# Token embedding, self-attention, then shared and routed expert layers

A Trainium2 kernel in raw Bass, and a series of changes to it. Each change is traced through the code, then its result is given.

Six blocks of 96 patch tokens are normalised, projected and normalised again, then joined with class and text tokens into `h`. Attention runs over four groups of four sequences: TensorE does products and transposes, ScalarE copies PSUM and takes the exponential, the Vector engine does statistics, rotation and softmax, and Pool does roots and sine products. Nine row tiles of the result are normalised into `hx`, routed, and scattered to `slots_d`; a shared expert and 25 slot tiles then go through hidden layers whose weights Pool splits into a ring of buffers. Each engine runs its own program, and counting semaphores such as `a_sin`, `a_rope`, `f_normed` and `y_ready` order them. `flat_tiles_after` of 1, 2, 3 and 4 gives tiles 0–1, 2–3, 4–5 and 6–8.

## The inputs

The reference program's inputs, by name, type and shape:

~~~text
x: float32 [16, 3, 96, 96]
txt: float32 [16, 32, 256]
L0_tok_cls_token: float32 [1, 1, 256]
L0_tok_cls_pos_embedding: float32 [1, 1, 256]
L0_tok_ln1_g: float32 [768]
L0_tok_ln1_b: float32 [768]
L0_tok_W: float32 [768, 256]
L0_tok_bias: float32 [256]
L0_tok_ln2_g: float32 [256]
L0_tok_ln2_b: float32 [256]
L0_attn_wq: float32 [256, 256]
L0_attn_wk: float32 [256, 256]
L0_attn_wv: float32 [256, 256]
L0_ffn_shared_up: float32 [1, 256, 1024]
L0_ffn_shared_down: float32 [1, 1024, 256]
L0_ffn_routed_up: float32 [8, 256, 1024]
L0_ffn_routed_down: float32 [8, 1024, 256]
L0_ffn_router_w: float32 [256, 8]
~~~

## The kernel

This version passes the check below. Parts that the changes do not touch are left out, as marked.

~~~python
from contextlib import ExitStack
import concourse.bass as bass
from concourse import mybir
F32 = mybir.dt.float32
F32R = mybir.dt.float32r
I32 = mybir.dt.int32
U32 = mybir.dt.uint32
ALU = mybir.AluOpType
ACT = mybir.ActivationFunctionType
AX = mybir.AxisListType
P = 128
NB, NPATCH, NTXT, D, F, NE = 16, 36, 32, 256, 1024, 8
SEQ = 1 + NPATCH + NTXT
T = NB * SEQ
PATCH = 768
EPS = 1e-5
KD = D // P
KF = F // P
TOK = 96
NTOK = NB * NPATCH // TOK
KP = PATCH // P
GB = 4
NG = NB // GB
GT = GB * SEQ
QSCALE = 1.0 / 16.0
NT = -(-T // P)
TPAD = NT * P
ROWS = [min(P, T - P * i) for i in range(NT)]
NBUF_FLAT = 3
LAG = 3
SG = 3
NSG = NT // SG
SN = SG * P
TILES = (2 * T - NE) // P + NE
XW = D + 5
C_TOK, C_EXP, C_GATE = D, D + 1, D + 3
CAP = -(-T // P)
RING = 3
EW = 2 * KD * F
UPW = KD * F
NX = NE + 1
S_VALID, S_RANK, S_THR, S_TILE = 0, NT, NT + NE, NT + NE + CAP
S_TOK = S_TILE + TILES
S_ONE = S_TOK + NT + 1
NSMALL = S_ONE + NE
def fusion_layer(nc, patches, txt, cls_token, cls_pos, ln1_gb, tok_w, tok_bias, ln2_g, ln2_b,
# ... lines 47 to 50 left out
    def sb(name, shape, dt=F32, where=ctx, side="left"):
        return where.enter_context(nc.sbuf_tensor(name, shape, dt, side=side))
    def sem(name):
        return ctx.enter_context(nc.semaphore(name))
    img_d = nc.dram_tensor("img_tokens", [NB * NPATCH, D], F32).ap()
    h2_d = nc.dram_tensor("h_after_attention", [T, D], F32).ap()
    slots_d = nc.dram_tensor("slots", [TILES * P, XW], F32).ap()
    with ctx:
# ... lines 59 to 91 left out
        ring0 = early.enter_context(nc.sbuf_tensor("ring0", [P, 2 * EW], F32))
        n = KP * D
        tw = ring0[:, 0:n].rearrange("p (k d) -> p k d", k=KP)
        pe = ring0[0:TOK, n:n + NTOK * D].rearrange("p (i d) -> p i d", i=NTOK)
        n += NTOK * D
        wqk = ring0[:, n:n + 2 * KD * D].rearrange("p (w k d) -> p w k d", w=2, k=KD)
        n += 2 * KD * D
        wvs = ring0[:, n:n + KD * D].rearrange("p (k d) -> p k d", k=KD)
        xp = sb("xp", [TOK, NTOK, PATCH], where=early)
        lngb = sb("lngb", [P, 2, KP], where=early)
        xT = sb("xT", [P, 2, KP, TOK], where=early)
        tt = sb("tt", [TOK, 3, D], where=early)
        vecs = sb("vecs", [TOK, 3, D], where=early)
        tst = sb("tst", [TOK, 2 * NTOK, 12], where=early)
        tmv = sb("tmv", [TOK, 2 * NTOK, 2], where=early)
        trs = sb("trs", [TOK, 2 * NTOK], where=early)
        clsr = sb("clsr", [1, 3, D], where=early)
        wqk2 = sb("wqk2", [P, 2, 2, KD, D], F32R, where=early)
        wv2 = sb("wv2", [P, 2, KD, D], F32R, where=early)
        rope = sb("rope", [P, 2, SEQ], where=early)
        h = sb("h", [SEQ, NB, D], where=early)
        hn = sb("hn", [SEQ, GB, D], where=early)
        ast = sb("ast", [SEQ, NG, GB, 6], where=early)
        amv = sb("amv", [SEQ, NG, GB, 2], where=early)
        ars = sb("ars", [SEQ, NG, GB], where=early)
        anb = sb("anb", [SEQ, NG, GB], where=early)
        hT = sb("hT", [P, 2, 2, KD, GT], F32R, where=early)
        qks = sb("qks", [P, 2, 2, GT], where=early)
        qsin = sb("qsin", [P, 2, 2, GT], where=early)
        qk = sb("qk", [P, 2, 2, GT], where=early)
        sc = sb("sc", [SEQ, GB, SEQ], where=early)
        pr = sb("pr", [SEQ, GB, SEQ], where=early)
        asm = sb("asm", [SEQ, 3, GB], where=early)
        prT = sb("prT", [SEQ, GB, SEQ], where=early)
        vv = xp[0:SEQ, 0:3, :].rearrange("p n w -> p (n w)")[:, 0:2 * GB * D].rearrange(
            "p (u b d) -> p u b d", u=2, b=GB)
# ... lines 128 to 137 left out
        ps = ctx.enter_context(nc.psum_tensor("ps", [P, 8, 512], F32))
# ... lines 139 to 178 left out
        needs = [-(-(P * i + ROWS[i]) // GT) for i in range(NT)]
        def flat_tiles_after(g):
            return [i for i in range(NT) if needs[i] == g]
        flat_bank = [2 + i % 2 if needs[i] < NG - 1 else 4 + 2 * (i % 2) for i in range(NT)]
# ... lines 183 to 189 left out
            with eng.Fori(0, pairs) as i:
                for c in range(2):
                    step(2 * i + (3 + c), (3 + c) % 2)
            for s in range(3 + 2 * pairs, TILES + 1):
                step(s, s % 2, x=s + 2 < TILES, up=s + 1 < TILES, tr=s < TILES)
        @block.sync
        def _(sp):
            for i in range(NTOK):
                sp.dma_start(xp[:, i, :], patches[TOK * i:TOK * (i + 1), :]).then_inc(patches_in[i], 16)
            for n, v in enumerate((tok_bias, ln2_g, ln2_b)):
                sp.dma_start(vecs[:, n, :], v.partition_broadcast(TOK)).then_inc(tok_vec_in, 16)
            sp.dma_start(clsr[:, 0, :], cls_token).then_inc(cls_in, 16)
            sp.dma_start(clsr[:, 1, :], cls_pos).then_inc(cls_in, 16)
            sp.dma_start(pe[:, :, :], c_pe).then_inc(pe_in, 16)
            sp.dma_start(h[1 + NPATCH:SEQ, :, :], txt.rearrange("b s d -> s b d")).then_inc(text_in, 16)
            for n, w in enumerate((wq, wk)):
                sp.dma_start(wqk[:, n, :, :], w.rearrange("(k p) d -> p k d", p=P)).then_inc(attn_w_in, 16)
            sp.dma_start(wvs[:, :, :], wv.rearrange("(k p) d -> p k d", p=P)).then_inc(attn_w_in, 16)
            sp.dma_start(rope[:, :, :], c_rope).then_inc(rope_in, 16)
            sp.dma_start(small[:, :], c_small).then_inc(consts_in, 16)
            sp.dma_start(rw[:, :, :], router_w.rearrange("(k p) e -> p k e", p=P)).then_inc(router_in, 16)
            sp.wait_ge(cls_ready, 1)
            sp.dma_start(h[0:1, :, :], clsr[0:1, 2:3, :].to_broadcast([1, NB, D])).then_inc(text_in, 16)
            g = 0
            for i in range(NTOK):
                sp.wait_ge(t_done, i + 1)
                sp.dma_start(img_d[TOK * i:TOK * (i + 1), :], tt[:, i % 3, :]).then_inc(img_out[i], 16)
                while g < NG and NPATCH * GB * (g + 1) <= TOK * (i + 1):
                    for j in range(i + 1):
                        sp.wait_ge(img_out[j], 16)
                    sp.dma_start(h[1:1 + NPATCH, GB * g:GB * (g + 1), :],
                                 img_d[NPATCH * GB * g:NPATCH * GB * (g + 1), :].rearrange("(b s) d -> s b d", s=NPATCH)
                                 ).then_inc(h_in[g], 16)
                    g += 1
            sp.wait_ge(empty_row, 1)
            sp.dma_start(slots_d.rearrange("(t p) w -> p t w", p=P),
                         gact[:, 0:1, 0:XW].to_broadcast([P, TILES, XW])).then_inc(slots_init, 16)
            sp.dma_start(out[T:T + P, :], gact[:, 0, 0:D]).then_inc(slots_init, 16)
            for g in range(NG):
                sp.wait_ge(a_h2, g + 1)
                sp.dma_start(h2_d[GT * g:GT * (g + 1), :].rearrange("(b s) d -> s b d", s=SEQ),
                             h[:, GB * g:GB * (g + 1), :]).then_inc(h2_out[g], 16)
                sp.wait_ge(h2_out[g], 16)
                for i in flat_tiles_after(g + 1):
                    if i >= NBUF_FLAT:
                        sp.wait_ge(f_base, i - NBUF_FLAT + 1)
                        sp.wait_ge(f_normed, i - NBUF_FLAT + 1)
                    n = i % NBUF_FLAT
                    sp.dma_start(h2f[0:ROWS[i], n, :], h2_d[P * i:P * i + ROWS[i], :]).then_inc(f_in[n], 16)
            for q in range(NSG - 1):
                sp.wait_ge(s_base, SG * (q + 1))
                sp.dma_start(out[SN * q:SN * (q + 1), :].rearrange("(i p) d -> p i d", p=P),
                             base[:, SG * q:SG * (q + 1), :]).then_inc(base_out, 16)
            sp.wait_ge(slots_out, 16 * 2 * NT)
            for t in range(2):
                sp.dma_start(xg[:, t, :], slots_d[P * t:P * (t + 1), :]).then_inc(x_in[t], 16)
            with sp.Fori(0, (TILES - 3) // 2) as i:
                for c in range(2):
                    sp.wait_ge(x_tr, 2 * i + (1 + c))
                    sp.wait_ge(x_meta, 2 * i + (1 + c))
                    sp.dma_start(xg[:, c, :], slots_d[bass.ds(2 * P * i + P * (2 + c), P), :]).then_inc(x_in[c], 16)
            t = TILES - 1
            sp.wait_ge(x_tr, t - 1)
            sp.wait_ge(x_meta, t - 1)
            sp.dma_start(xg[:, t % 2, :], slots_d[P * t:P * (t + 1), :]).then_inc(x_in[t % 2], 16)
            sp.wait_ge(y_out, 16 * TILES)
        @block.gpsimd
        def _(pool):
            link_count = [0]
            def link(ins):
                link_count[0] += 1
                ins.then_inc(s_pool, 1)
                pool.wait_ge(s_pool, link_count[0])
            def load_weights(n):
                if n < 2 * NX:
                    if n >= 2:
                        pool.wait_ge(w_free, n - 1)
                    pool.dma_start(stage[:, n % 2, :], (w_up, w_dn)[n % 2][n // 2, :, :]).then_inc(w_in[n % 2], 16)
            def tiles_before(x):
                return pool.value_load(tend_int[0:1, x - 1:x], min_val=0, max_val=TILES)
# ... lines 270 to 274 left out
            def turn_done(x):
                pool.wait_ge(w_free, 2 * x + 2)
                pool.sem_inc(w_ready, 4)
            def prepare_half(x, part):
                if x > RING and part == 0:
                    pool.wait_ge(ffn_done, tiles_before(x - RING) + 1)
                    pool.sem_inc(slot_free, 1)
                elif x == RING and part == 0:
                    pool.wait_ge(ffn_done, 1)
                split(x, part, 0, UPW).then_inc(w_free, 1)
                if part == 1:
                    turn_done(x)
                load_weights(2 * x + part + 2)
            link(nc.gpsimd.memset(half_neg[:, :], -0.5))
            pool.sem_inc(half_ready, 1)
            nc.gpsimd.memset(hT_n[:, :, :, T:TPAD].bitcast(F32), 0.0).then_inc(pads, 1)
            def root(o, i, n, done):
                nc.gpsimd.tensor_tensor(o, i, half_neg[0:n, 0:o.shape[-1]], ALU.pow).then_inc(done, 1)
            def attention_root(g):
                pool.wait_ge(a_stats, g + 1)
                root(ars[:, g, :], amv[:, g, :, 1], SEQ, a_rstd)
            for k in range(NTOK + 4):
                if k < NTOK:
                    pool.wait_ge(t_stats, k + 1)
                    root(trs[:, k:k + 1], tmv[:, k, 1:2], TOK, t_rstd)
                if k == NTOK + 3:
                    attention_root(1)
                i = k - 4
                if 0 <= i < NTOK:
                    pool.wait_ge(t_norm2, i + 1)
                    o = tt[:, i % 3, :]
                    link(nc.gpsimd.tensor_tensor(o, o, vecs[:, 1, :], ALU.mult))
                    nc.gpsimd.tensor_tensor(o, o, pe[:, i, :], ALU.add).then_inc(t_done, 1)
                if k == NTOK + 1:
                    attention_root(0)
                i = k - 3
                if 0 <= i < NTOK:
                    pool.wait_ge(t_stats2, i + 1)
                    root(trs[:, NTOK + i:NTOK + i + 1], tmv[:, NTOK + i, 1:2], TOK, t_rstd2)
                if k == 3:
                    pool.wait_ge(tok_vec_in, 48)
                    pool.wait_ge(pe_in, 16)
                    link(nc.gpsimd.tensor_tensor(pe[:, :, :], pe[:, :, :],
                                                 vecs[:, 2:3, :].to_broadcast([TOK, NTOK, D]), ALU.add))
                    pool.wait_ge(cls_in, 32)
                    nc.gpsimd.tensor_tensor(clsr[:, 2, :], clsr[:, 0, :], clsr[:, 1, :], ALU.add).then_inc(cls_ready, 1)
                if k in (1, 2):
                    load_weights(k - 1)
            def attention_sin(g):
                if g == 0:
                    pool.wait_ge(rope_in, 16)
                if g >= 1:
                    pool.wait_ge(a_rope, g)
                for n in (1, 0):
                    pool.wait_ge(a_qks, 2 * g + 2 - n)
                    last = nc.gpsimd.tensor_tensor(
                        qsin[:, n, :, :].rearrange("p w (b s) -> p (w b) s", b=GB),
                        qks[:, n, :, :].rearrange("p w (b s) -> p (w b) s", b=GB),
                        rope[:, 1:2, :].to_broadcast([P, 2 * GB, SEQ]), ALU.mult)
                    last.then_inc(a_sin, 1)
            def flat_roots(g):
                for i in flat_tiles_after(g):
                    pool.wait_ge(f_stats, i + 1)
                    root(rs2[0:ROWS[i], i:i + 1], mv2[0:ROWS[i], i, 1:2], ROWS[i], f_rstd)
            def flat_bases(g):
                for i in flat_tiles_after(g):
                    pool.wait_ge(f_normed, i + 1)
                    r = ROWS[i]
                    nc.gpsimd.tensor_tensor(base[0:r, i, :], h2f[0:r, i % NBUF_FLAT, :], hx[0:r, i, 0:D],
                                            ALU.add).then_inc(f_base, 1)
            def shared_piece(n):
                part = n // 2
                last = split(0, part, UPW // 2 * (n % 2), UPW // 2 * (n % 2 + 1))
                if n % 2:
                    last.then_inc(w_free, 1)
                    if n == 3:
                        turn_done(0)
                    load_weights(part + 2)
            attention_root(2)
            attention_sin(0)
            pool.wait_ge(a_w, 1)
            pool.wait_ge(t_mm, NTOK)
            shared_piece(0)
            attention_root(3)
            for g in range(NG):
                if g + 1 < NG:
                    attention_sin(g + 1)
                if g < 3:
                    shared_piece(g + 1)
                flat_roots(g)
                flat_bases(g)
            pool.wait_ge(a_h2, NG)
            for g in range(NG):
                pool.wait_ge(h2_out[g], 16)
            split(1, 0, 0, UPW // 2)
            flat_roots(NG)
            split(1, 0, UPW // 2, UPW).then_inc(w_free, 1)
            load_weights(4)
            flat_bases(NG)
            prepare_half(1, 1)
            pool.wait_ge(slots_init, 32)
            pool.wait_ge(r_slots, 1)
            for i in range(NT):
                for k in range(2):
                    pool.indirect_dma_start(
                        slots_d, bass.IndirectOffsetOnAxis(ap=slot_i[0:ROWS[i], k, i:i + 1].bitcast(U32), axis=0),
                        hx[0:ROWS[i], i, :], None).then_inc(slots_out, 16)
            for x in range(2, NX):
                for part in range(2):
                    prepare_half(x, part)
            pool.wait_ge(base_out, 16 * (NSG + 1))
            pool.wait_ge(r_additions, 1)
            for t in range(TILES):
                if t >= 1:
                    pool.wait_ge(y_out, pool.value_load(additions[0:1, t:t + 1], min_val=16, max_val=16 * TILES))
                    pool.sem_inc(rows_free, 1)
                pool.wait_ge(y_ready, t + 1)
                pool.indirect_dma_start(out, bass.IndirectOffsetOnAxis(ap=dest[:, t:t + 1].bitcast(U32), axis=0),
                                        y_all[:, t, :], None, compute_op=ALU.add).then_inc(y_out, 16)
        @block.scalar
        def _(act):
            act.dma_start(mats[:, :, :], c_mats).then_inc(first_in, 16)
            act.dma_start(lngb[:, :, :], ln1_gb).then_inc(first_in, 16)
            act.dma_start(tw[:, :, :], tok_w.rearrange("(k p) d -> p k d", p=P)).then_inc(tok_w_in, 16)
            act.wait_ge(half_ready, 1)
            nc.scalar.activation(warm[:, :], half_neg[:, 0:1], ACT.Identity)
            act.wait_ge(first_in, 32)
            for i in range(NTOK):
                act.wait_ge(t_tr, i + 1)
                if i >= 2:
                    act.wait_ge(t_mm, i - 1)
                for c in range(KP):
                    last = nc.scalar.activation(xT[:, i % 2, c, :],
                                                ps[:, 2 * (i % 2) + c // 3, TOK * (c % 3):TOK * (c % 3 + 1)],
                                                ACT.Identity, bias=lngb[:, 1, c:c + 1], scale=lngb[:, 0, c:c + 1])
                last.then_inc(t_aff, 1)
            def attention_norm(g):
                act.wait_ge(a_rstd, g + 1)
                act.wait_ge(a_norm_in, g + 1)
                if g >= 1:
                    act.wait_ge(a_tr, g)
                for b in range(GB):
                    last = nc.scalar.activation(hn[:, b, :], h[:, GB * g + b, :], ACT.Identity,
                                                bias=anb[:, g, b:b + 1], scale=ars[:, g, b:b + 1])
                last.then_inc(a_normed, 1)
            def attention_copy(g):
                act.wait_ge(a_tr, g + 1)
                if g >= 2:
                    act.wait_ge(a_v, g - 1)
                nc.scalar.activation(hT[:, g % 2, 0, :, :], ps[:, 0:2, 0:GT], ACT.Copy).then_inc(a_hT, 1)
            def attention_halves(g):
                act.wait_ge(a_qk, g + 1)
                if g >= 1:
                    act.wait_ge(a_sin, 2 * g)
                    act.wait_ge(a_rope, g)
                for n in (1, 0):
                    nc.scalar.activation(qks[:, n, :, :], ps[:, 2 + 2 * n:4 + 2 * n, 0:GT], ACT.Copy).then_inc(a_qks, 1)
            def attention_values(g):
                act.wait_ge(a_v, g + 1)
                if g >= 2:
                    act.wait_ge(a_pv, g - 1)
                nc.scalar.activation(vv[:, g % 2, :, :].rearrange("p (a b) d -> p a (b d)", a=2),
                                     ps[0:SEQ, 6:8, :], ACT.Copy).then_inc(a_vs, 1)
            def attention_exp(g):
                act.wait_ge(a_sub, g + 1)
                if g >= 1:
                    act.wait_ge(a_pT, g)
                nc.scalar.activation(pr[:, :, :], sc[:, :, :], ACT.Exp, scale=QSCALE).then_inc(a_exp, 1)
            def flat_high(tiles):
                for i in tiles:
                    act.wait_ge(f_tr, i + 1)
                    nc.scalar.activation(hT_n[:, 0, :, P * i:P * i + ROWS[i]],
                                         ps[:, flat_bank[i], 0:KD * P].rearrange("p (k t) -> p k t", k=KD)[:, :, 0:ROWS[i]],
                                         ACT.Copy).then_inc(f_hi, 1)
            attention_norm(0)
            attention_copy(0)
            attention_norm(1)
            attention_halves(0)
            attention_values(0)
            attention_copy(1)
            attention_norm(2)
            for g in range(NG):
                attention_exp(g)
                if g == NG - 1:
                    flat_high(flat_tiles_after(g - 1))
                if g + 1 < NG:
                    attention_halves(g + 1)
                if g + 2 < NG:
                    attention_copy(g + 2)
                if g + 1 < NG:
                    flat_high(flat_tiles_after(g - 1))
                    attention_values(g + 1)
                if g + 3 < NG:
                    attention_norm(g + 3)
            def shared_act(n0, n1):
                for n in range(n0, n1):
                    act.wait_ge(s_up, n + 1)
                    if n >= 2:
                        act.wait_ge(s_lo, n - 1)
                    nc.scalar.activation(gact[:, n % 2, :], ps[:, up_bank[n % 2], 0:SN], ACT.Gelu).then_inc(s_act, 1)
            act.wait_ge(slots_init, 32)
            def logits_copy(q):
                act.wait_ge(l_turned, q + 1)
                nc.scalar.activation(lturn[:, SN * q:SN * (q + 1)], ps[0:NE, 7, 0:SN], ACT.Copy).then_inc(l_taken, 1)
            shared_act(0, 5)
            flat_high(flat_tiles_after(NG - 1))
            logits_copy(0)
            shared_act(5, 6)
# ... lines 483 to 523 left out
        def _(te):
            def transpose(o, i, n):
                return nc.tensor.transpose(o, i, ident[0:n, 0:n])
            def ring_place(turn):
                return nc.s_assert_within(turn % 4, 0, RING - 1,
                                          skip_runtime_bounds_check_because="eplace is made of a place in the ring")
# ... lines 530 to 538 left out
            def tok_product(i):
# ... lines 540 to 542 left out
                for c in range(KP):
                    last = nc.tensor.matmul(ps[0:TOK, 4 + i % 2, 0:D], xT[:, i % 2, c, :], tw[:, c, :],
                                            start=c == 0, stop=c == KP - 1)
                last.then_inc(t_mm, 1)
            tok_transposes(0)
            te.wait_ge(tok_w_in, 16)
# ... lines 549 to 552 left out
            def attention_transposes(g):
                te.wait_ge(a_normed, g + 1)
                if g >= 1:
                    te.wait_ge(a_low, g)
                if g >= 3:
                    te.wait_ge(a_h2, g - 2)
                for b in range(GB):
                    for c in range(KD):
                        last = transpose(ps[:, c, SEQ * b:SEQ * (b + 1)], hn[:, b, P * c:P * (c + 1)], SEQ)
                last.then_inc(a_tr, 1)
            def attention_qk(g):
                te.wait_ge(a_low, g + 1)
                if g == 0:
                    te.wait_ge(a_w, 1)
                    te.wait_ge(t_stats2, NTOK)
                else:
# ... lines 569 to 574 left out
                last.then_inc(a_qk, 1)
            def attention_v(g):
                if g >= 1:
                    te.wait_ge(a_sub, g)
                    te.wait_ge(a_pTs, g)
                for b in (2, 3, 0, 1):
                    last = split_product(ps[0:SEQ, 6 + b // 2, D * (b % 2):D * (b % 2 + 1)],
                                         [([hT[:, g % 2, v, c, SEQ * b:SEQ * (b + 1)] for v in range(2)],
                                           [wv2[:, v, c, :] for v in range(2)]) for c in range(KD)])
                last.then_inc(a_v, 1)
            def attention_scores(g):
                te.wait_ge(a_rope, g + 1)
                te.wait_ge(a_vs, g + 1)
                for b in range(GB):
                    for c in range(KD):
                        last = nc.tensor.matmul(ps[0:SEQ, 7, SEQ * b:SEQ * (b + 1)], qk[:, c, 0, SEQ * b:SEQ * (b + 1)],
                                                qk[:, c, 1, SEQ * b:SEQ * (b + 1)], start=c == 0, stop=c == KD - 1)
                last.then_inc(a_scores, 1)
            def attention_probs(g):
                te.wait_ge(a_exp, g + 1)
                for b in range(GB):
                    last = transpose(ps[0:SEQ, 6, SEQ * b:SEQ * (b + 1)], pr[:, b, :], SEQ)
                last.then_inc(a_pT, 1)
            def attention_out(g):
                te.wait_ge(a_pTs, g + 1)
                te.wait_ge(a_low, min(g + 3, NG))
                for b in range(GB):
                    last = nc.tensor.matmul(ps[0:SEQ, b // 2, D * (b % 2):D * (b % 2 + 1)], prT[:, b, :],
                                            vv[:, g % 2, b, :], start=True, stop=True)
                last.then_inc(a_pv, 1)
            def flat_transposes(tiles):
                for i in tiles:
                    te.wait_ge(f_normed, i + 1)
                    if flat_bank[i] >= 2:
                        te.wait_ge(a_qks, 2 * NG)
                    if flat_bank[i] == 6:
                        te.wait_ge(a_pTs, NG)
                    if i >= 2:
                        te.wait_ge(f_lo, i - 1)
                    for c in range(KD):
                        last = transpose(ps[:, flat_bank[i], P * c:P * c + ROWS[i]],
                                         hx[0:ROWS[i], i, P * c:P * (c + 1)], ROWS[i])
                    last.then_inc(f_tr, 1)
# ... lines 618 to 637 left out
            def router(q):
# ... lines 639 to 643 left out
                split_product(ps[0:NE, 7, 0:SN],
                              [([rws[:, v, c, :] for v in range(2)],
                                [hT_n[:, v, c, SN * q:SN * (q + 1)] for v in range(2)])
                               for c in range(KD)]).then_inc(l_turned, 1)
            def router_turn():
                te.wait_ge(l_taken, NSG)
# ... lines 650 to 677 left out
            def shared_steps(n0, n1):
                for n in range(n0, n1):
                    shared_up(n, n + 1)
                    shared_down(n - LAG, n - LAG + 1)
            attention_transposes(0)
            attention_qk(0)
            attention_v(0)
            attention_transposes(1)
            attention_scores(0)
            for g in range(NG - 1):
                attention_qk(g + 1)
                attention_probs(g)
                if g + 2 < NG:
                    attention_transposes(g + 2)
                flat_transposes(flat_tiles_after(g - 1))
                attention_v(g + 1)
                attention_out(g)
                attention_scores(g + 1)
            flat_transposes(flat_tiles_after(NG - 2))
            attention_probs(NG - 1)
            te.wait_ge(w_ready, 4)
            te.wait_ge(f_lo, len([i for i in range(NT) if needs[i] < NG - 1]))
            shared_up(0, 1)
            attention_out(NG - 1)
            shared_up(1, 3)
            te.wait_ge(pads, 1)
            shared_steps(3, 5)
            flat_transposes(flat_tiles_after(NG - 1))
            router(0)
            shared_steps(5, 7)
            flat_transposes(flat_tiles_after(NG)[:-1])
            router(1)
            flat_transposes(flat_tiles_after(NG)[-1:])
# ... lines 711 to 723 left out
            for n in range(NSG * KF - LAG, NSG * KF):
                if n + 1 == NSG * KF:
                    te.wait_ge(r_tiles, 1)
                    first_turn = te.value_load(eplace[0:1, 0:1], min_val=4, max_val=4 * NX + RING)
                shared_down(n, n + 1)
# ... lines 729 to 732 left out
            def step(s, c, first=False, x=True, up=True, tr=True):
                if x:
                    x_transposes(s, c, first)
                if up:
# ... lines 737 to 744 left out
                    for half in range(2):
                        if not (first and s < 0):
                            te.wait_ge(e_act, 2 * s + (1 + half))
                        split_product(ps[:, hidden_bank + half, :],
                                      [([xgT[:, 1 - c, v, k, :] for v in range(2)],
                                        [w[:, v, F * k + 512 * half:F * k + 512 * (half + 1)] for v in range(2)])
                                       for k in range(KD)]).then_inc(e_up, 1)
                if tr:
                    if first and s == 0:
# ... lines 754 to 775 left out
        def _(dve):
            v = nc.vector
            link_count = [0]
            def link(ins):
                link_count[0] += 1
                ins.then_inc(s_dve, 1)
                dve.wait_ge(s_dve, link_count[0])
            def tok_stats(i):
# ... lines 784 to 787 left out
                link(v.bn_aggr(tmv[:, i, :], tst[:, i, :]))
                v.tensor_scalar(tmv[:, i, 1:2], tmv[:, i, 1:2], EPS, None, ALU.add).then_inc(t_stats, 1)
            def tok_norm(i):
                dve.wait_ge(t_rstd, i + 1)
                v.tensor_scalar(xp[:, i, :], xp[:, i, :], tmv[:, i, 0:1], trs[:, i:i + 1], ALU.subtract,
                                ALU.mult).then_inc(t_normed, 1)
            def tok_stats2(i):
                dve.wait_ge(t_mm, i + 1)
                if i == 0:
                    dve.wait_ge(tok_vec_in, 48)
                if i >= 3:
                    dve.wait_ge(img_out[i - 3], 16)
                n = NTOK + i
                link(v.tensor_tensor(tt[:, i % 3, :], ps[0:TOK, 4 + i % 2, 0:D], vecs[:, 0, :], ALU.add))
                link(v.bn_stats(tst[:, n, 0:6], tt[:, i % 3, :]))
                link(v.bn_aggr(tmv[:, n, :], tst[:, n, 0:6]))
                v.tensor_scalar(tmv[:, n, 1:2], tmv[:, n, 1:2], EPS, None, ALU.add).then_inc(t_stats2, 1)
            def tok_norm2(i):
                dve.wait_ge(t_rstd2, i + 1)
                v.tensor_scalar(tt[:, i % 3, :], tt[:, i % 3, :], tmv[:, NTOK + i, 0:1], trs[:, NTOK + i:NTOK + i + 1],
                                ALU.subtract, ALU.mult).then_inc(t_norm2, 1)
            cos = rope[:, 0:1, :].to_broadcast([P, 2 * GB, SEQ])
            def attention_front(g):
                dve.wait_ge(h_in[g], 16)
                if g == 0:
                    dve.wait_ge(text_in, 32)
                for b in range(GB):
                    last = v.bn_stats(ast[:, g, b, :], h[:, GB * g + b, :])
                link(last)
                for b in range(GB):
                    last = v.bn_aggr(amv[:, g, b, :], ast[:, g, b, :])
                link(last)
                v.tensor_scalar(amv[:, g, :, 1], amv[:, g, :, 1], EPS, None, ALU.add).then_inc(a_stats, 1)
            def attention_bias(g):
                dve.wait_ge(a_rstd, g + 1)
                v.scalar_tensor_tensor(out=anb[:, g, :], in0=amv[:, g, :, 0], scalar=-1.0, in1=ars[:, g, :],
                                       op0=ALU.mult, op1=ALU.mult).then_inc(a_norm_in, 1)
            def attention_low(g):
                dve.wait_ge(a_hT, g + 1)
                v.tensor_tensor(hT[:, g % 2, 1, :, :], ps[:, 0:2, 0:GT], hT[:, g % 2, 0, :, :].bitcast(F32),
                                ALU.subtract).then_inc(a_low, 1)
            def attention_weights():
                dve.wait_ge(attn_w_in, 48)
                v.tensor_copy(wqk2[:, 0, :, :, :], wqk[:, :, :, :])
                link(v.tensor_copy(wv2[:, 0, :, :], wvs[:, :, :]))
                v.tensor_tensor(wqk2[:, 1, :, :, :], wqk[:, :, :, :], wqk2[:, 0, :, :, :].bitcast(F32), ALU.subtract)
                v.tensor_tensor(wv2[:, 1, :, :], wvs[:, :, :], wv2[:, 0, :, :].bitcast(F32),
                                ALU.subtract).then_inc(a_w, 1)
            def attention_rope(g):
                if g == 0:
                    dve.wait_ge(rope_in, 16)
                else:
                    dve.wait_ge(a_scores, g)
                wide = lambda x: x.rearrange("p w (b s) -> p (w b) s", b=GB)
                for n in (1, 0):
                    dve.wait_ge(a_qks, 2 * g + 2 - n)
                    last = v.tensor_tensor(wide(qk[:, n, :, :]), wide(qks[:, n, :, :]), cos, ALU.mult)
                link(last)
                if 1 <= g < NG - 1:
                    attention_low(g + 1)
                dve.wait_ge(a_sin, 2 * g + 1)
                link(v.tensor_tensor(qk[:, 0, :, :], qk[:, 0, :, :], qsin[:, 1, :, :], ALU.add))
                dve.wait_ge(a_sin, 2 * g + 2)
                v.tensor_tensor(qk[:, 1, :, :], qk[:, 1, :, :], qsin[:, 0, :, :], ALU.subtract).then_inc(a_rope, 1)
            def attention_softmax(g):
                dve.wait_ge(a_scores, g + 1)
                s3 = ps[0:SEQ, 7, 0:GT].rearrange("p (b s) -> p b s", b=GB)
                link(v.tensor_reduce(asm[:, 0, :], s3, AX.X, ALU.max))
                if g >= 1:
                    dve.wait_ge(a_exp, g)
                v.tensor_tensor(sc[:, :, :], s3, asm[:, 0, :].unsqueeze(2).to_broadcast([SEQ, GB, SEQ]),
                                ALU.subtract).then_inc(a_sub, 1)
            def attention_sums(g):
                dve.wait_ge(a_exp, g + 1)
                link(v.tensor_reduce(asm[:, 1, :], pr[:, :, :], AX.X, ALU.add))
                link(v.reciprocal(asm[:, 2, :], asm[:, 1, :]))
            def attention_probs(g):
                dve.wait_ge(a_pT, g + 1)
                if g >= 1:
                    dve.wait_ge(a_pv, g)
                v.tensor_copy(prT[:, :, :], ps[0:SEQ, 6, 0:GT].rearrange("p (b s) -> p b s", b=GB)).then_inc(a_pTs, 1)
            def attention_end(g):
                dve.wait_ge(a_pv, g + 1)
                for b in range(GB):
                    last = v.scalar_tensor_tensor(
                        out=h[:, GB * g + b, :], in0=ps[0:SEQ, b // 2, D * (b % 2):D * (b % 2 + 1)],
                        scalar=asm[:, 2, b:b + 1], in1=h[:, GB * g + b, :], op0=ALU.mult, op1=ALU.add)
                last.then_inc(a_h2, 1)
            def flat_stats(i):
                r = ROWS[i]
                dve.wait_ge(f_in[i % NBUF_FLAT], 16 * (i // NBUF_FLAT + 1))
                link(v.bn_stats(st2[0:r, i, :], h2f[0:r, i % NBUF_FLAT, :]))
                link(v.bn_aggr(mv2[0:r, i, :], st2[0:r, i, :]))
                v.tensor_scalar(mv2[0:r, i, 1:2], mv2[0:r, i, 1:2], EPS, None, ALU.add).then_inc(f_stats, 1)
            def flat_norm(i):
                r = ROWS[i]
                dve.wait_ge(f_rstd, i + 1)
                v.tensor_scalar(hx[0:r, i, 0:D], h2f[0:r, i % NBUF_FLAT, :], mv2[0:r, i, 0:1], rs2[0:r, i:i + 1], ALU.subtract,
                                ALU.mult).then_inc(f_normed, 1)
            def flat_low(tiles):
                for i in tiles:
# ... lines 889 to 891 left out
                    v.tensor_tensor(hT_n[:, 1, :, cols],
                                    ps[:, flat_bank[i], 0:KD * P].rearrange("p (k t) -> p k t", k=KD)[:, :, 0:r],
                                    hT_n[:, 0, :, cols].bitcast(F32), ALU.subtract).then_inc(f_lo, 1)
            for k in range(NTOK + 4):
# ... lines 896 to 898 left out
                    tok_norm(k - 1)
                if k == NTOK + 3:
                    attention_low(0)
                if 0 <= k - 4 < NTOK:
                    tok_norm2(k - 4)
                if k == NTOK + 1:
                    attention_front(0)
                if 0 <= k - 3 < NTOK:
                    tok_stats2(k - 3)
                if k == NTOK:
                    attention_weights()
                if k == NTOK + 1:
                    attention_bias(0)
            attention_front(1)
            attention_bias(1)
            dve.wait_ge(consts_in, 16)
            link(v.memset(gact[:, 0, 0:XW], 0.0))
            v.memset(gact[:, 0, C_EXP:C_EXP + 2], -1.0)
            v.tensor_copy(gact[:, 0, C_TOK:C_TOK + 1], small[:, S_TOK + NT:S_TOK + NT + 1]).then_inc(empty_row, 1)
            v.tensor_copy(hx[:, :, C_TOK], small[:, S_TOK:S_TOK + NT])
            dve.wait_ge(router_in, 16)
            link(v.tensor_copy(rws[:, 0, :, :], rw[:, :, :]))
            v.tensor_tensor(rws[:, 1, :, :], rw[:, :, :], rws[:, 0, :, :].bitcast(F32), ALU.subtract).then_inc(rws_ready, 1)
            def shared_parts(n0, n1):
                for n in range(n0, n1):
                    q, f = n // KF, n % KF
                    dve.wait_ge(s_act, n + 1)
                    if q >= 1:
                        dve.wait_ge(s_down, n - KF + 1)
                    link(v.tensor_copy(hid[:, 0, f, :], gact[:, n % 2, :]))
                    v.tensor_tensor(hid[:, 1, f, :], gact[:, n % 2, :], hid[:, 0, f, :].bitcast(F32),
                                    ALU.subtract).then_inc(s_lo, 1)
            def shared_end(i0, i1):
                for i in range(i0, i1):
                    dve.wait_ge(s_down, KF * (i // SG + 1))
                    dve.wait_ge(f_base, i + 1)
                    r = ROWS[i]
                    v.tensor_tensor(base[0:r, i, :], base[0:r, i, :], ps[0:r, down_bank[i % SG], 0:D], ALU.add).then_inc(s_base, 1)
            attention_front(2)
            attention_rope(0)
            attention_low(1)
            attention_bias(2)
            for g in range(NG):
                attention_softmax(g)
                for i in flat_tiles_after(g - 1):
                    flat_norm(i)
                if g == 0:
                    attention_front(3)
                if g == NG - 1:
                    flat_low(flat_tiles_after(g - 1))
                attention_sums(g)
                attention_probs(g)
                if g == NG - 1:
                    dve.wait_ge(slots_init, 32)
                    shared_parts(0, 1)
                    attention_end(g)
                    shared_parts(1, 2)
                if g + 1 < NG:
                    attention_rope(g + 1)
                    if g == 0:
                        attention_bias(3)
                    flat_low(flat_tiles_after(g - 1))
                for i in flat_tiles_after(g):
                    flat_stats(i)
                if g + 1 < NG:
                    attention_end(g)
            for i in flat_tiles_after(NG - 1):
                flat_norm(i)
            shared_parts(2, 3)
            flat_low(flat_tiles_after(NG - 1))
            shared_parts(3, 4)
            for i in flat_tiles_after(NG):
                flat_stats(i)
            for i in flat_tiles_after(NG):
                flat_norm(i)
            shared_parts(4, 5)
            flat_low(flat_tiles_after(NG))
            shared_parts(5, KF)
            n3 = lambda a: a.rearrange("p (n e) -> p n e", e=NE)
            over_e = lambda a: a.unsqueeze(2).to_broadcast([P, NT, NE])
            rank = small[:, S_RANK:S_RANK + NE].unsqueeze(1).to_broadcast([P, NT, NE])
            dve.wait_ge(logits, 1)
            lg = n3(ps[:, 7, SN:SN + NT * NE])
# ... lines 982 to 1034 left out
            link(v.tensor_scalar(ekeep[:, 1, :], etab[0:1, :], 5.0, 5.0, ALU.mult, ALU.add))
            v.tensor_tensor(eplace[:, :], ekeep[:, 0, :], ekeep[:, 1, :], ALU.add).then_inc(r_tiles, 1)
            shared_parts(KF + 4, 2 * KF + 2)
            shared_end(SG, 2 * SG)
# ... lines 1039 to 1059 left out
            link(v.tensor_tensor(ytab[:, 0, :], ytab[:, 0, :], ytab[:, 1, :], ALU.max))
            v.tensor_scalar(additions[:, :], ytab[:, 0, :], 1.0, 16.0, ALU.max, ALU.mult).then_inc(r_additions, 1)
            def step(s, c, first=False, x=True, up=True, tr=True):
                if x:
# ... lines 1064 to 1071 left out
                if not (first and s < 1):
                    dve.wait_ge(ffn_done, s + 1)
                    dve.wait_ge(x_meta, s)
                    v.tensor_scalar(y_all[:, bass.ds(s - 1, 1), :].rearrange("p a d -> p (a d)"), ps[:, 5, 0:D],
                                    gate[:, bass.ds(s - 1, 1)], None, ALU.mult).then_inc(y_ready, 1)
            run_steps(dve, step)
def kernel(**inputs):
# ... lines 1079 to 1114 left out
    for name, v in arrays.items():
        data[f"in_{name}"] = np.ascontiguousarray(v)
        args[name] = nc.dram_tensor(f"in_{name}", v.shape, F32, kind="ExternalInput").ap()
    args["out"] = nc.dram_tensor("out_tokens", (T + P, D), F32, kind="ExternalOutput").ap()
# ... lines 1119 to 1122 left out
~~~

## The check

Each version is built for the chip and then run in the instruction-level simulator with its race detector on. The run must end, and the outputs must be finite and agree with the reference within bounds. A version can fail by a data race (a PSUM bank conflict among them), a semaphore race, a deadlock, NaN or inf, wrong values, a read of memory that it has not written, or a refusal by the build. The simulator fills memory that was never written with NaN and refuses most reads of bytes that still belong to an earlier tile.

## Change 1, to the kernel above

This one passes the check and is taken as given; later changes start from it.

~~~diff
--- before.py
+++ after.py
@@ -196,11 +196,11 @@
         def _(sp):
             for i in range(NTOK):
                 sp.dma_start(xp[:, i, :], patches[TOK * i:TOK * (i + 1), :]).then_inc(patches_in[i], 16)
+            sp.dma_start(pe[:, :, :], c_pe).then_inc(pe_in, 16)
             for n, v in enumerate((tok_bias, ln2_g, ln2_b)):
                 sp.dma_start(vecs[:, n, :], v.partition_broadcast(TOK)).then_inc(tok_vec_in, 16)
             sp.dma_start(clsr[:, 0, :], cls_token).then_inc(cls_in, 16)
             sp.dma_start(clsr[:, 1, :], cls_pos).then_inc(cls_in, 16)
-            sp.dma_start(pe[:, :, :], c_pe).then_inc(pe_in, 16)
             sp.dma_start(h[1 + NPATCH:SEQ, :, :], txt.rearrange("b s d -> s b d")).then_inc(text_in, 16)
             for n, w in enumerate((wq, wk)):
                 sp.dma_start(wqk[:, n, :, :], w.rearrange("(k p) d -> p k d", p=P)).then_inc(attn_w_in, 16)
@@ -325,13 +325,12 @@
                     pool.wait_ge(rope_in, 16)
                 if g >= 1:
                     pool.wait_ge(a_rope, g)
-                for n in (1, 0):
+                for n in (1, 0) if g >= 1 else (1,):
                     pool.wait_ge(a_qks, 2 * g + 2 - n)
-                    last = nc.gpsimd.tensor_tensor(
+                    nc.gpsimd.tensor_tensor(
                         qsin[:, n, :, :].rearrange("p w (b s) -> p (w b) s", b=GB),
                         qks[:, n, :, :].rearrange("p w (b s) -> p (w b) s", b=GB),
-                        rope[:, 1:2, :].to_broadcast([P, 2 * GB, SEQ]), ALU.mult)
-                    last.then_inc(a_sin, 1)
+                        rope[:, 1:2, :].to_broadcast([P, 2 * GB, SEQ]), ALU.mult).then_inc(a_sin, 1 if g >= 1 else 2)
             def flat_roots(g):
                 for i in flat_tiles_after(g):
                     pool.wait_ge(f_stats, i + 1)
@@ -359,9 +358,11 @@
             for g in range(NG):
                 if g + 1 < NG:
                     attention_sin(g + 1)
-                if g < 3:
+                if g < NG - 2:
                     shared_piece(g + 1)
                 flat_roots(g)
+                if g == NG - 2:
+                    shared_piece(g + 1)
                 flat_bases(g)
             pool.wait_ge(a_h2, NG)
             for g in range(NG):
@@ -454,16 +455,16 @@
             attention_copy(1)
             attention_norm(2)
             for g in range(NG):
-                attention_exp(g)
                 if g == NG - 1:
                     flat_high(flat_tiles_after(g - 1))
+                attention_exp(g)
                 if g + 1 < NG:
                     attention_halves(g + 1)
                 if g + 2 < NG:
                     attention_copy(g + 2)
                 if g + 1 < NG:
+                    attention_values(g + 1)
                     flat_high(flat_tiles_after(g - 1))
-                    attention_values(g + 1)
                 if g + 3 < NG:
                     attention_norm(g + 3)
             def shared_act(n0, n1):
@@ -689,8 +690,8 @@
                 attention_probs(g)
                 if g + 2 < NG:
                     attention_transposes(g + 2)
+                attention_v(g + 1)
                 flat_transposes(flat_tiles_after(g - 1))
-                attention_v(g + 1)
                 attention_out(g)
                 attention_scores(g + 1)
             flat_transposes(flat_tiles_after(NG - 2))
@@ -806,7 +807,7 @@
                 dve.wait_ge(t_rstd2, i + 1)
                 v.tensor_scalar(tt[:, i % 3, :], tt[:, i % 3, :], tmv[:, NTOK + i, 0:1], trs[:, NTOK + i:NTOK + i + 1],
                                 ALU.subtract, ALU.mult).then_inc(t_norm2, 1)
-            cos = rope[:, 0:1, :].to_broadcast([P, 2 * GB, SEQ])
+            cos, sin = (rope[:, n:n + 1, :].to_broadcast([P, 2 * GB, SEQ]) for n in range(2))
             def attention_front(g):
                 dve.wait_ge(h_in[g], 16)
                 if g == 0:
@@ -842,6 +843,8 @@
                 for n in (1, 0):
                     dve.wait_ge(a_qks, 2 * g + 2 - n)
                     last = v.tensor_tensor(wide(qk[:, n, :, :]), wide(qks[:, n, :, :]), cos, ALU.mult)
+                if g == 0:
+                    last = v.tensor_tensor(wide(qsin[:, 0, :, :]), wide(qks[:, 0, :, :]), sin, ALU.mult)
                 link(last)
                 if 1 <= g < NG - 1:
                     attention_low(g + 1)
@@ -905,10 +908,9 @@
                     attention_front(0)
                 if 0 <= k - 3 < NTOK:
                     tok_stats2(k - 3)
-                if k == NTOK:
-                    attention_weights()
                 if k == NTOK + 1:
                     attention_bias(0)
+                    attention_weights()
             attention_front(1)
             attention_bias(1)
             dve.wait_ge(consts_in, 16)
~~~

## Change 2, on top of change 1

~~~diff
--- before.py
+++ after.py
@@ -297,6 +297,13 @@
                 if k < NTOK:
                     pool.wait_ge(t_stats, k + 1)
                     root(trs[:, k:k + 1], tmv[:, k, 1:2], TOK, t_rstd)
+                if k == 3:
+                    pool.wait_ge(tok_vec_in, 48)
+                    pool.wait_ge(pe_in, 16)
+                    link(nc.gpsimd.tensor_tensor(pe[:, :, :], pe[:, :, :],
+                                                 vecs[:, 2:3, :].to_broadcast([TOK, NTOK, D]), ALU.add))
+                    pool.wait_ge(cls_in, 32)
+                    nc.gpsimd.tensor_tensor(clsr[:, 2, :], clsr[:, 0, :], clsr[:, 1, :], ALU.add).then_inc(cls_ready, 1)
                 if k == NTOK + 3:
                     attention_root(1)
                 i = k - 4
@@ -311,13 +318,6 @@
                 if 0 <= i < NTOK:
                     pool.wait_ge(t_stats2, i + 1)
                     root(trs[:, NTOK + i:NTOK + i + 1], tmv[:, NTOK + i, 1:2], TOK, t_rstd2)
-                if k == 3:
-                    pool.wait_ge(tok_vec_in, 48)
-                    pool.wait_ge(pe_in, 16)
-                    link(nc.gpsimd.tensor_tensor(pe[:, :, :], pe[:, :, :],
-                                                 vecs[:, 2:3, :].to_broadcast([TOK, NTOK, D]), ALU.add))
-                    pool.wait_ge(cls_in, 32)
-                    nc.gpsimd.tensor_tensor(clsr[:, 2, :], clsr[:, 0, :], clsr[:, 1, :], ALU.add).then_inc(cls_ready, 1)
                 if k in (1, 2):
                     load_weights(k - 1)
             def attention_sin(g):
@@ -325,12 +325,16 @@
                     pool.wait_ge(rope_in, 16)
                 if g >= 1:
                     pool.wait_ge(a_rope, g)
-                for n in (1, 0) if g >= 1 else (1,):
+                for n in (1, 0):
                     pool.wait_ge(a_qks, 2 * g + 2 - n)
-                    nc.gpsimd.tensor_tensor(
+                    if g == 0 and n == 0:
+                        pool.sem_inc(a_sin, 1)
+                        break
+                    last = nc.gpsimd.tensor_tensor(
                         qsin[:, n, :, :].rearrange("p w (b s) -> p (w b) s", b=GB),
                         qks[:, n, :, :].rearrange("p w (b s) -> p (w b) s", b=GB),
-                        rope[:, 1:2, :].to_broadcast([P, 2 * GB, SEQ]), ALU.mult).then_inc(a_sin, 1 if g >= 1 else 2)
+                        rope[:, 1:2, :].to_broadcast([P, 2 * GB, SEQ]), ALU.mult)
+                    last.then_inc(a_sin, 1)
             def flat_roots(g):
                 for i in flat_tiles_after(g):
                     pool.wait_ge(f_stats, i + 1)
@@ -942,8 +946,9 @@
             attention_bias(2)
             for g in range(NG):
                 attention_softmax(g)
-                for i in flat_tiles_after(g - 1):
-                    flat_norm(i)
+                if g < NG - 1:
+                    for i in flat_tiles_after(g - 1):
+                        flat_norm(i)
                 if g == 0:
                     attention_front(3)
                 if g == NG - 1:
@@ -964,6 +969,9 @@
                     flat_stats(i)
                 if g + 1 < NG:
                     attention_end(g)
+                if g == NG - 2:
+                    for i in flat_tiles_after(g):
+                        flat_norm(i)
             for i in flat_tiles_after(NG - 1):
                 flat_norm(i)
             shared_parts(2, 3)
~~~

The change moves the `pe` and `clsr` additions earlier on Pool, signals `a_sin` separately for each half of the first group, and runs one group's `flat_norm` before the last `attention_softmax`. Two things are to be checked: whether `a_sin` at 1 implies that `qsin[:, 1]` is written, and whether the `f_rstd` that the earlier `flat_norm` awaits can arrive without later Vector work.

Pool's `attention_sin(0)` issues the product into `qsin[:, 1]` with `last.then_inc(a_sin, 1)`, waits for `a_qks` 2, runs `pool.sem_inc(a_sin, 1)` and breaks. `a_qks` 2 comes from ScalarE's second copy in `attention_halves(0)`, which does not depend on Pool's product. The Trainium skill's page "PSUM — Partial Sum Buffer" states that a sequencer-only instruction waits for earlier ones to be dispatched, not completed. So the `sem_inc` can take `a_sin` from 0 to 1 while the product still runs. `dve.wait_ge(a_sin, 2 * g + 1)`, a wait for 1 at `g = 0`, passes on either increment.

The early `flat_norm` covers tiles 2 and 3 at the end of Vector pass 2. `flat_roots(2)` needs `f_stats` 4, raised earlier in that pass; Pool's work before it needs `f_normed` 2, `a_rope` 3 and `a_qks` 8, all earlier too. That place holds.

At the first, the Vector engine's next line adds `qsin[:, 1, :, :]` into `qk[:, 0, :, :]`. A count of 1 does not say that this half is written, so the wait is a semaphore race.

Verdict: it fails with a semaphore race.

Result: the version failed with a semaphore race.

~~~text
SemaphoreRace: DVE (I-4091) waits for semaphore $149 a_sin >= 1, which can be met by Pool (I-255) (incremented it to 1) and also by Pool (I-257) (incremented it to 2): on hardware the wait may pass after either.
~~~

## Change 3, on top of change 1

~~~diff
--- before.py
+++ after.py
@@ -297,6 +297,13 @@
                 if k < NTOK:
                     pool.wait_ge(t_stats, k + 1)
                     root(trs[:, k:k + 1], tmv[:, k, 1:2], TOK, t_rstd)
+                if k == 3:
+                    pool.wait_ge(tok_vec_in, 48)
+                    pool.wait_ge(pe_in, 16)
+                    link(nc.gpsimd.tensor_tensor(pe[:, :, :], pe[:, :, :],
+                                                 vecs[:, 2:3, :].to_broadcast([TOK, NTOK, D]), ALU.add))
+                    pool.wait_ge(cls_in, 32)
+                    nc.gpsimd.tensor_tensor(clsr[:, 2, :], clsr[:, 0, :], clsr[:, 1, :], ALU.add).then_inc(cls_ready, 1)
                 if k == NTOK + 3:
                     attention_root(1)
                 i = k - 4
@@ -311,13 +318,6 @@
                 if 0 <= i < NTOK:
                     pool.wait_ge(t_stats2, i + 1)
                     root(trs[:, NTOK + i:NTOK + i + 1], tmv[:, NTOK + i, 1:2], TOK, t_rstd2)
-                if k == 3:
-                    pool.wait_ge(tok_vec_in, 48)
-                    pool.wait_ge(pe_in, 16)
-                    link(nc.gpsimd.tensor_tensor(pe[:, :, :], pe[:, :, :],
-                                                 vecs[:, 2:3, :].to_broadcast([TOK, NTOK, D]), ALU.add))
-                    pool.wait_ge(cls_in, 32)
-                    nc.gpsimd.tensor_tensor(clsr[:, 2, :], clsr[:, 0, :], clsr[:, 1, :], ALU.add).then_inc(cls_ready, 1)
                 if k in (1, 2):
                     load_weights(k - 1)
             def attention_sin(g):
@@ -351,18 +351,14 @@
                     load_weights(part + 2)
             attention_root(2)
             attention_sin(0)
-            pool.wait_ge(a_w, 1)
-            pool.wait_ge(t_mm, NTOK)
             shared_piece(0)
             attention_root(3)
             for g in range(NG):
                 if g + 1 < NG:
                     attention_sin(g + 1)
-                if g < NG - 2:
+                if g < 3:
                     shared_piece(g + 1)
                 flat_roots(g)
-                if g == NG - 2:
-                    shared_piece(g + 1)
                 flat_bases(g)
             pool.wait_ge(a_h2, NG)
             for g in range(NG):
@@ -384,7 +380,7 @@
                 for part in range(2):
                     prepare_half(x, part)
             pool.wait_ge(base_out, 16 * (NSG + 1))
-            pool.wait_ge(r_additions, 1)
+            pool.wait_ge(r_tiles, 1)
             for t in range(TILES):
                 if t >= 1:
                     pool.wait_ge(y_out, pool.value_load(additions[0:1, t:t + 1], min_val=16, max_val=16 * TILES))
@@ -397,8 +393,6 @@
             act.dma_start(mats[:, :, :], c_mats).then_inc(first_in, 16)
             act.dma_start(lngb[:, :, :], ln1_gb).then_inc(first_in, 16)
             act.dma_start(tw[:, :, :], tok_w.rearrange("(k p) d -> p k d", p=P)).then_inc(tok_w_in, 16)
-            act.wait_ge(half_ready, 1)
-            nc.scalar.activation(warm[:, :], half_neg[:, 0:1], ACT.Identity)
             act.wait_ge(first_in, 32)
             for i in range(NTOK):
                 act.wait_ge(t_tr, i + 1)
~~~

The change moves the `pe` and `clsr` additions earlier, restores the `shared_piece` order, drops the `a_w` and `t_mm` waits and the warm-up activation, and has the output loop await `r_tiles`. Two things are to be checked: whether `shared_piece(0)` writes `ring0` only after the last reads of `tw`, `wqk` and `wvs`, and whether `additions` is complete before Pool loads it.

`ring0` holds `tw`, read by TensorE's token products up to `t_mm` 6, and `wqk` and `wvs`, read by `attention_weights` up to `a_w` 1. Before `shared_piece(0)` Pool runs `attention_sin(0)`, which waits for `a_qks` 1. ScalarE raises that in `attention_halves(0)` after `a_qk` 1. TensorE raises `a_qk` in `attention_qk(0)` only after `te.wait_ge(a_w, 1)` and `te.wait_ge(t_stats2, NTOK)`, and the sixth `t_stats2` follows `dve.wait_ge(t_mm, i + 1)` with `i = 5`. The two deleted waits are implied by this chain. `pe` is read by Pool itself, earlier in its own program; `shared_piece(0)` does not write its columns, and Pool's `link` wait inside that piece covers those reads before the later pieces write there.

The Vector engine raises `r_tiles` with `eplace`, before it writes `additions`, so that wait alone orders nothing there. Pool first loads `additions` at `t = 1`, after the `y_ready` 1 wait of `t = 0`. The first `y_ready` increment sits on a Vector instruction in `run_steps(dve, step)`, behind the write of `additions`. The Trainium skill's page "PSUM — Partial Sum Buffer" states that the Vector queue is a strict FIFO and that an increment attached to an engine instruction fires when that instruction completes. `additions` is therefore complete before Pool loads it.

Verdict: it passes the check.

Result: the version passed the check.

## Change 4, on top of change 1

~~~diff
--- before.py
+++ after.py
@@ -297,6 +297,13 @@
                 if k < NTOK:
                     pool.wait_ge(t_stats, k + 1)
                     root(trs[:, k:k + 1], tmv[:, k, 1:2], TOK, t_rstd)
+                if k == 3:
+                    pool.wait_ge(tok_vec_in, 48)
+                    pool.wait_ge(pe_in, 16)
+                    link(nc.gpsimd.tensor_tensor(pe[:, :, :], pe[:, :, :],
+                                                 vecs[:, 2:3, :].to_broadcast([TOK, NTOK, D]), ALU.add))
+                    pool.wait_ge(cls_in, 32)
+                    nc.gpsimd.tensor_tensor(clsr[:, 2, :], clsr[:, 0, :], clsr[:, 1, :], ALU.add).then_inc(cls_ready, 1)
                 if k == NTOK + 3:
                     attention_root(1)
                 i = k - 4
@@ -311,13 +318,6 @@
                 if 0 <= i < NTOK:
                     pool.wait_ge(t_stats2, i + 1)
                     root(trs[:, NTOK + i:NTOK + i + 1], tmv[:, NTOK + i, 1:2], TOK, t_rstd2)
-                if k == 3:
-                    pool.wait_ge(tok_vec_in, 48)
-                    pool.wait_ge(pe_in, 16)
-                    link(nc.gpsimd.tensor_tensor(pe[:, :, :], pe[:, :, :],
-                                                 vecs[:, 2:3, :].to_broadcast([TOK, NTOK, D]), ALU.add))
-                    pool.wait_ge(cls_in, 32)
-                    nc.gpsimd.tensor_tensor(clsr[:, 2, :], clsr[:, 0, :], clsr[:, 1, :], ALU.add).then_inc(cls_ready, 1)
                 if k in (1, 2):
                     load_weights(k - 1)
             def attention_sin(g):
@@ -942,8 +942,9 @@
             attention_bias(2)
             for g in range(NG):
                 attention_softmax(g)
-                for i in flat_tiles_after(g - 1):
-                    flat_norm(i)
+                if g < NG - 1:
+                    for i in flat_tiles_after(g - 1):
+                        flat_norm(i)
                 if g == 0:
                     attention_front(3)
                 if g == NG - 1:
@@ -964,6 +965,9 @@
                     flat_stats(i)
                 if g + 1 < NG:
                     attention_end(g)
+                if g == NG - 2:
+                    for i in flat_tiles_after(g):
+                        flat_norm(i)
             for i in flat_tiles_after(NG - 1):
                 flat_norm(i)
             shared_parts(2, 3)
~~~

The change moves the `pe` and `clsr` additions ahead of Pool's `t_rstd2` root at `k == 3`, and runs `flat_norm` for one group's tiles before the last `attention_softmax`. Two things are to be checked: whether Pool can finish those additions without needing anything its delayed `t_rstd2` root releases, and whether the `f_rstd` that the earlier `flat_norm` awaits depends on no later Vector instruction.

At `k == 3` Pool now waits for `tok_vec_in` 48, `pe_in` 16 and `cls_in` 32 ahead of its wait for `t_stats2` 1. Three `vecs` loads, one `pe` load and two `clsr` loads give exactly these counts, and the sync queue issues all six before its first wait, `sp.wait_ge(cls_ready, 1)`. The `link` after the `pe` addition waits on Pool's own count, 2 after the memset's 1. Nothing here needs a `t_rstd2` root, so the additions end and the root follows.

The early `flat_norm` handles tiles 2 and 3 after `attention_end(2)` and awaits `f_rstd` 4. `flat_roots(2)` needs `f_stats` 4, raised by `flat_stats` before `attention_end(2)` in the same Vector pass. Tile 3's load needs `f_base` 1 and `f_normed` 1, from tile 0.

Pool reaches `flat_roots(2)` through `flat_bases(1)`, which needs `f_normed` 2, and `attention_sin(3)`, which needs `a_rope` 3 and `a_qks` 8. The Vector part of these precedes `attention_end(2)`, and ScalarE's copies for `a_qks` 8 need `a_qk` 4, `a_sin` 6 and `a_rope` 3. The roots need no later Vector instruction.

Verdict: it passes the check.

Result: the version passed the check.
